# A change to a kernel

A Trainium2 kernel in Tile for eight cores. Each change is traced through the code before it is run; then its result is given, and at the end why.

## The inputs

From the reference program:

~~~python
kernel_name = 'mk_adj_resnorm_d1_adj_r2_368dfd'
_drawn_inputs = setup_float32
def setup_float32(seed: int=0):
    np.random.seed(seed)
    _w = jnp.asarray
    def _rec_inputs():
        import jax
        import jax.numpy as jnp
        _gk = jax.random.key(0)
        x = -0.0005963 + 1.001 * jax.random.normal(jax.random.fold_in(_gk, 1), (2048, 256), jnp.float32)
        _a = jax.random.bernoulli(jax.random.fold_in(_gk, 2), 0.0078125, (2048, 2048))
        _a = jnp.logical_or(_a, jnp.swapaxes(_a, -1, -2))
        _a = jnp.logical_or(_a, jnp.eye(2048, dtype=bool))
        _af = _a.astype(jnp.float32)
        adj = _af
        return (x, adj)
    x, adj = _rec_inputs()
    def _L0_gnn_setup():
        import jax, jax.numpy as jnp
        import numpy as np
        N = 3072
        D_IN = 256
        D_OUT = 256
        DENSITY = 0.005
        key = jax.random.key(0)
        ks = jax.random.split(key, 12)
        x = jax.random.normal(ks[0], (N, D_IN), dtype=jnp.float32)
        adj_a = (jax.random.uniform(ks[1], (N, N)) < DENSITY).astype(jnp.float32)
        adj_b = (jax.random.uniform(ks[2], (N, N)) < DENSITY).astype(jnp.float32)
        W_sa = jax.random.normal(ks[3], (D_IN, D_OUT), dtype=jnp.float32) * (1.414 / np.sqrt(D_IN + D_OUT))
        a_sa = jax.random.normal(ks[4], (1, 2 * D_OUT), dtype=jnp.float32) * (1.414 / np.sqrt(1 + 2 * D_OUT))
        stdv = 1.0 / np.sqrt(D_OUT)
        W_gcnb = jax.random.uniform(ks[5], (D_IN, D_OUT), minval=-stdv, maxval=stdv, dtype=jnp.float32)
        b_gcnb = jax.random.uniform(ks[6], (D_OUT,), minval=-stdv, maxval=stdv, dtype=jnp.float32)
        s = 1.0 / np.sqrt(2 * D_IN)
        Wa = jax.random.uniform(ks[7], (1, 2 * D_IN), minval=-s, maxval=s, dtype=jnp.float32)
        ba = jax.random.uniform(ks[8], (1,), minval=-s, maxval=s, dtype=jnp.float32)
        Wb = jax.random.uniform(ks[9], (1, 2 * D_IN), minval=-s, maxval=s, dtype=jnp.float32)
        bb = jax.random.uniform(ks[10], (1,), minval=-s, maxval=s, dtype=jnp.float32)
        return {'x': x, 'adj_a': adj_a, 'adj_b': adj_b, 'W_sa': W_sa, 'a_sa': a_sa, 'W_gcnb': W_gcnb, 'b_gcnb': b_gcnb, 'Wa': Wa, 'ba': ba, 'Wb': Wb, 'bb': bb}
    _L0_gnn_all = _L0_gnn_setup()
    _L0_gnn_in = {k: v for k, v in _L0_gnn_all.items() if k in ('W_sa', 'a_sa', 'W_gcnb', 'b_gcnb', 'Wa', 'ba', 'Wb', 'bb')}
    del _L0_gnn_all
    return {'x': x, 'adj': adj, 'L0_gnn_W_sa': _L0_gnn_in['W_sa'], 'L0_gnn_a_sa': _L0_gnn_in['a_sa'], 'L0_gnn_W_gcnb': _L0_gnn_in['W_gcnb'], 'L0_gnn_b_gcnb': _L0_gnn_in['b_gcnb'], 'L0_gnn_Wa': _L0_gnn_in['Wa'], 'L0_gnn_ba': _L0_gnn_in['ba'], 'L0_gnn_Wb': _L0_gnn_in['Wb'], 'L0_gnn_bb': _L0_gnn_in['bb']}
def setup_float32(seed=0):
    import zlib
    import numpy as np
    out = dict(_drawn_inputs(seed))
    spreads = {}
    factors = {'L0_gnn_a_sa': 5.401, 'L0_gnn_b_gcnb': 8.0, 'L0_gnn_Wa': 4.394}
    for name, (base, spread) in spreads.items():
        noise = np.random.default_rng([zlib.crc32(name.encode()), seed]).standard_normal(out[name].shape)
        drawn = base * np.exp(spread * noise) if base else spread * noise
        out[name] = jnp.asarray(drawn.astype(out[name].dtype))
    for name, factor in factors.items():
        out[name] = (out[name] * factor).astype(out[name].dtype)
    return out
def setup_inputs():
    return {k: jnp.asarray(v).astype(jnp.bfloat16) for k, v in setup_float32(0).items()}
~~~

## The kernel

This version passes the check below.

~~~python
import math
import concourse.bass as bass
import concourse.tile as tile
from concourse import mybir
from concourse.libnrt import ArmIdentity
from concourse.masks import make_identity
from concourse.replica_groups import get_dma_mask_from_physical, logical_to_physical_core_id
BF = mybir.dt.bfloat16
F32 = mybir.dt.float32
ACT = mybir.ActivationFunctionType
ALU = mybir.AluOpType
AX = mybir.AxisListType
P = 128
N = 2048
D = 256
R = 256
NT = N // P
NODE = 128
NWARM = 10
def input_shard_spec():
    return {"adj": (("core_a", "core_b", "hbm"), None)}
def kernel(tc, ins, outs):
    nc = tc.nc
    x, adj = ins["x"], ins["adj"]
    W_sa, a_sa = ins["L0_gnn_W_sa"], ins["L0_gnn_a_sa"]
    W_g, b_g = ins["L0_gnn_W_gcnb"], ins["L0_gnn_b_gcnb"]
    Wa, ba, Wb, bb = (ins["L0_gnn_" + k] for k in ("Wa", "ba", "Wb", "bb"))
    out = outs[0]
    PE, V, S, G = nc.tensor, nc.vector, nc.scalar, nc.gpsimd
    def mm(o, l, r, start=False, stop=False):
        PE.matmul(o, lhsT=l, rhs=r, start=start, stop=stop, skip_group_check=True)
    with (
        tc.sbuf_pool(name="sb", bufs=1) as sb,
        tc.psum_pool(name="ps", bufs=1) as ps,
        tc.manual_schedule(),
    ):
        wsa = sb.tile([P, 2, D], BF, name="wsa")
        acol = sb.tile([P, 4], BF, name="acol")
        arow = sb.tile([1, 2 * D], BF, name="arow")
        xown = sb.tile([P, 2, D], BF, name="xown")
        x_sb = sb.tile([P, NT, D], BF, name="x_sb")
        adj_sb = sb.tile([P, 2, N], BF, name="adj_sb")
        wgx = sb.tile([P, 2, D + 2], BF, name="wgx")
        brow = sb.tile([P, 2], BF, name="brow")
        bbc = sb.tile([P, D], BF, name="bbc")
        vb = sb.tile([P, 2, D], F32, name="vb")
        half = sb.tile([P, 1], F32, name="half")
        wab = sb.tile([P, 2, 2], BF, name="wab")
        wxl = sb.tile([P, 2, 2], BF, name="wxl")
        wcol = sb.tile([P, 2, 4], BF, name="wcol")
        slp = sb.tile([P, 2, 2], BF, name="slp")
        ident = sb.tile([P, P], BF, name="ident")
        ones = sb.tile([P, R], BF, name="ones")
        mhalf = sb.tile([P, 2], F32, name="mhalf")
        lneps = sb.tile([P, 1], F32, name="lneps")
        every = [sb.tile([P, 7, D], BF, name=f"every{t}") for t in range(2)]
        mine = [sb.tile([P, D], BF, name=f"mine{t}") for t in range(2)]
        st = sb.tile([P, 2, 9], F32, name="st")
        junk = sb.tile([P, 1], F32, name="junk")
        sro = sb.tile([P, 2], F32, name="sro")
        srg = sb.tile([P, 8, 2], F32, name="srg")
        def load_x(eng, lo, hi):
            eng.dma_start(out=x_sb[:, lo:hi, :], in_=x[P * lo : P * hi, :].rearrange("(t p) d -> p t d", p=P))
        def load_adj(eng, q):
            eng.dma_start(
                out=adj_sb[:, :, 512 * q : 512 * q + 512],
                in_=adj[:, 512 * q : 512 * q + 512].rearrange("(t p) j -> p t j", t=2),
            )
        nc.sync.dma_start(out=wsa[:], in_=W_sa.rearrange("(c p) d -> p c d", p=P))
        load_adj(nc.sync, 0)
        nc.sync.dma_start(out=arow[:], in_=a_sa[:, :])
        pid = S.partition_id()
        S.dma_start(out=xown[:], in_=x[bass.ds(pid * R, R), :].rearrange("(t p) d -> p t d", t=2))
        load_x(nc.sync, 0, 4)
        load_adj(nc.sync, 1)
        load_adj(nc.sync, 2)
        load_x(nc.sync, 4, 8)
        load_x(nc.sync, 8, 12)
        V.memset(ones[:], 1.0)
        V.memset(brow[:], 0.0)
        make_identity(nc, ident[:])
        G.memset(mhalf[:], -0.5)
        G.memset(half[:], 0.5)
        G.memset(lneps[:], math.log(1e-5))
        S.activation(junk[:], lneps[:], ACT.Exp)
        for t in range(2):
            V.memset(every[t][:], 0.0)
        V.memset(st[:, :, 6:8], 0.0)
        V.memset(st[:, :, 8:9], 4e-5 * D)
        pm = ps.tile([P, 512], F32, name="pm")
        psl = ps.tile([P, 512], F32, name="psl")
        pT = ps.tile([P, 2, R], F32, name="pT")
        pP = [ps.tile([P, 512], F32, name=f"pP{c}") for c in range(2)]
        def tr_tile(dt, name):
            return ps.tile([P, 1024 if dt == BF else 512], dt, name=name, tag="tr", bufs=3)
        adjT = sb.tile([P, NT, R], BF, name="adjT")
        e1 = sb.tile([P, NT, R], BF, name="e1")
        dm = sb.tile([P, NT, R], BF, name="dm")
        e2 = sb.tile([P, NT, R], BF, name="e2")
        xd = sb.tile([P, NT, D], BF, name="xd")
        dj = sb.tile([P, NT], F32, name="dj")
        djb = sb.tile([P, NT], BF, name="djb")
        xTo = sb.tile([P, 2, R], BF, name="xTo")
        eps = sb.tile([P, 2], F32, name="eps")
        wsaT = sb.tile([P, 2, D], BF, name="wsaT")
        Tb = sb.tile([P, 2, R], BF, name="Tb")
        gate = sb.tile([P, 2, 4], F32, name="gate")
        v1 = sb.tile([P, 2, D], F32, name="v1")
        Pb = sb.tile([P, 2, R], BF, name="Pb")
        rs = sb.tile([P, 2], F32, name="rs")
        x2 = sb.tile([P, 2, D], BF, name="x2")
        mv = sb.tile([P, 2, 2], F32, name="mv")
        rstd = sb.tile([P, 2], F32, name="rstd")
        z = [sb.tile([P, D], F32, name=f"z{t}") for t in range(2)]
        th = [sb.tile([P, D], BF, name=f"th{t}") for t in range(2)]
        y = [sb.tile([P, D], BF, name=f"y{t}") for t in range(2)]
        pas = {}
        def warm(n):
            for _ in range(n):
                mm(pP[1][:, 0:R], ones[:, 0:P], ones[:], start=True, stop=True)
        def nsr(j):
            return srg[:, j // 2, j % 2 : j % 2 + 1]
        def scaled_x(eng, lo, hi):
            for j in range(lo, hi):
                eng.tensor_scalar(xd[:, j, :], x_sb[:, j, :], dj[:, j : j + 1], 0.0, op0=ALU.mult, op1=ALU.add)
        def adj_transposes(q, lo=0, hi=4, into=None):
            dst = tr_tile(BF, f"pa{q}")[:] if into is None else into
            for u in range(lo, hi):
                pas[4 * q + u] = dst
                j = 4 * q + u
                for t in range(2):
                    PE.transpose(
                        dst[:, u * R + t * P : u * R + t * P + P], adj_sb[:, t, j * P : j * P + P], ident[:]
                    )
        def adj_evac(q, copy, lo=0, hi=4):
            copy(adjT[:, 4 * q + lo : 4 * q + hi, :].rearrange("p t i -> p (t i)"), pas[4 * q + lo][:, R * lo : R * hi])
        def t_mms(q, lo=0, hi=4):
            for j in range(4 * q + lo, 4 * q + hi):
                for c in range(2):
                    mm(pT[:, c, :], x_sb[:, j, c * P : c * P + P], adjT[:, j, :],
                       start=j == 0 and c == 0, stop=j == NT - 1)
        def rowsums(q, t):
            for j in range(4 * q, 4 * q + 4):
                mm(pm[:, t : t + 1], e2[:, j, t * P : t * P + P], djb[:, j : j + 1],
                   start=j == 0 and t == 0, stop=j == NT - 1)
        def p_mms(q, lo=0, hi=R, cs=(0, 1), tiles=range(4)):
            for j in (4 * q + u for u in tiles):
                for c in cs:
                    mm(pP[c][:, lo:hi], xd[:, j, c * P : c * P + P], e2[:, j, lo:hi],
                       start=j == 0, stop=j == NT - 1)
        def exps(q, lo=0, hi=4):
            for j in range(4 * q + lo, 4 * q + hi):
                S.activation(e1[:, j, :], psl[:, 0:R], ACT.Exp, bias=nsr(j))
        def masks(q):
            js = slice(4 * q, 4 * q + 4)
            V.tensor_scalar(dm[:, js, :], adjT[:, js, :], 0.0, None, op0=ALU.not_equal)
        def mins(q, by_half=False, hs=(0, 1)):
            for h in hs:
                if by_half:
                    w = (slice(None), slice(4 * q, 4 * q + 4), slice(P * h, P * h + P))
                else:
                    w = (slice(None), slice(4 * q + 2 * h, 4 * q + 2 * h + 2), slice(None))
                V.tensor_tensor(e2[w], e1[w], dm[w], op=ALU.min)
        with tc.collective(replica_groups=[list(range(8))], shared_outs=[srg[:]], sems=1) as cc:
            for o, src in enumerate((ba, bb)):
                G.dma_start(out=brow[0:1, o : o + 1], in_=src.rearrange("(o d) -> o d", o=1))
            warm(NWARM)
            ptw = tr_tile(BF, "ptw")
            for dc in range(2):
                for kc in range(2):
                    PE.transpose(
                        ptw[:, dc * D + kc * P : dc * D + kc * P + P], wsa[:, kc, dc * P : dc * P + P], ident[:]
                    )
            V.tensor_copy(wsaT[:].rearrange("p a b -> p (a b)"), ptw[:, 0:512])
            adj_transposes(0, 0, 2)
            pac = pm[:, 8:12]
            for c in range(4):
                mm(pac[:, c : c + 1], arow[:, P * c : P * c + P], ones[0:1, 0:1], start=c == 0, stop=True)
            V.tensor_copy(acol[:], pac)
            adj_evac(0, S.copy, 0, 2)
            pxo = [tr_tile(BF, "pxo"), pP[0][:].bitcast(BF)]
            for kc in range(2):
                for t in range(2):
                    PE.transpose(pxo[kc][:, t * P : t * P + P], xown[:, t, kc * P : kc * P + P], ident[:])
            pw = pm[:, 16:20].rearrange("p (k s) -> p k s", k=2)
            for kc in range(2):
                for dc in range(2):
                    mm(pw[:, kc, :], wsaT[:, dc, kc * P : kc * P + P],
                       acol[:].rearrange("p (s c) -> p c s", s=2)[:, dc, :],
                       start=kc == 0 and dc == 0, stop=dc == 1)
            V.tensor_copy(xTo[:, 0, :], pxo[0][:, 0:R])
            V.tensor_scalar(wcol[:, :, 0:2], pw, -0.99, None, op0=ALU.mult)
            V.tensor_copy(xTo[:, 1, :], pxo[1][:, 0:R])
            V.scalar_tensor_tensor(
                wcol[:, :, 2:4], in0=pw, scalar=-0.99, in1=wcol[:, :, 0:2], op0=ALU.mult, op1=ALU.subtract
            )
            adj_transposes(0, 2, 4, into=tr_tile(BF, "pa0b")[:])
            adj_evac(0, S.copy, 2, 4)
            t_mms(0, 0, 1)
            psc = pm[:, 32:36].rearrange("p (t s) -> p t s", t=2)
            for t in range(2):
                for k, (kc, v) in enumerate(((0, 0), (1, 0), (0, 2), (1, 2))):
                    mm(psc[:, t, :], xTo[:, kc, t * P : t * P + P], wcol[:, kc, v : v + 2],
                       start=t == 0 and k == 0, stop=k == 3)
            V.tensor_copy(sro[:], psc[:, :, 1])
            V.memset(adj_sb[:, 0, 1536:1537], 0.0)
            t_mms(0, 1, 2)
            inc = cc.remote_dma_broadcast_einops(srg[:], sro[:], remote_sem=cc.sems[0], repeat="R p f -> S p R f")
            load_adj(nc.sync, 3)
            load_x(nc.sync, 12, 16)
            nc.sync.dma_start(out=wgx[:, :, 0:D], in_=W_g.rearrange("(c p) d -> p c d", p=P))
            nc.sync.dma_start(out=bbc[:], in_=b_g.rearrange("(o d) -> o d", o=1).to_broadcast([P, D]))
            with nc.allow_non_contiguous_dma(reason="small columns"):
                for g, w in enumerate((Wa, Wb)):
                    cols = w.rearrange("o (c p) -> p (o c)", p=P)
                    nc.sync.dma_start(out=wab[:, :, g], in_=cols[:, 0:2])
                    nc.sync.dma_start(out=wxl[:, :, g], in_=cols[:, 2:4])
            cc.wait_inc(cc.sems[0], inc, acquire=[srg[:]])
        with tc.collective(replica_groups=[list(range(8))], shared_outs=[every[0][:], every[1][:]], sems=4) as cc:
            V.tensor_copy(slp[:, :, 0], psc[:, :, 0])
            V.tensor_tensor(slp[:, :, 1], psc[:, :, 0], slp[:, :, 0], op=ALU.subtract)
            S.activation(eps[:], psc[:, :, 0], ACT.Exp, bias=lneps[:], scale=-0.01 / 0.99)
            adj_transposes(1)
            adj_evac(1, V.tensor_copy)
            for t in range(2):
                for v in range(2):
                    mm(psl[:, t * P : t * P + P], slp[:, t, v : v + 1].to_broadcast([P, P]), ident[:],
                       start=t == 0 and v == 0, stop=v == 1)
            adj_transposes(2)
            t_mms(0, 2, 4)
            S.activation(dj[:], srg[:].rearrange("p a b -> p (a b)"), ACT.Exp, scale=0.01 / 0.99)
            G.tensor_copy(djb[:], dj[:])
            scaled_x(G, 0, 14)
            G.tensor_copy(wgx[:, :, D : D + 2], wab[:])
            exps(0)
            adj_evac(2, V.tensor_copy)
            masks(0)
            masks(1)
            t_mms(1)
            mins(0)
            exps(1)
            masks(2)
            t_mms(2)
            adj_transposes(3)
            mins(1, hs=(0,))
            adj_evac(3, V.tensor_copy)
            mins(1, hs=(1,))
            exps(2)
            p_mms(0)
            for t in range(2):
                rowsums(0, t)
            masks(3)
            t_mms(3)
            mins(2)
            scaled_x(V, 14, 16)
            p_mms(1)
            for t in range(2):
                rowsums(1, t)
            exps(3, 0, 2)
            exps(3, 2, 4)
            S.copy(Tb[:], pT[:])
            V.tensor_scalar(x2[:], xown[:], 2.0, None, op0=ALU.mult)
            mins(3, by_half=True)
            pv = [tr_tile(F32, f"pv{t}") for t in range(2)]
            def value_mms(t):
                ts = slice(t * P, t * P + P)
                mm(pv[t][:, D : D + 2], ones[:, 0:P], brow[:], start=True)
                for c in range(2):
                    mm(pv[t][:, D : D + 2], xTo[:, c, ts], wxl[:, c, :])
                for c in range(2):
                    mm(pv[t][:, 0 : D + 2], Tb[:, c, ts], wgx[:, c, :], stop=c == 1)
            def gates(t):
                S.activation(gate[:, t, 0:2], pv[t][:, D : D + 2], ACT.Tanh, scale=0.5)
            def value_bias(t):
                V.tensor_tensor(vb[:, t, :], pv[t][:, 0:D], bbc[:], op=ALU.add)
            def value_gate(t):
                S.activation(gate[:, t, 0:2], gate[:, t, 0:2], ACT.Identity, bias=half[:], scale=0.5)
            def value_scale(t):
                S.activation(v1[:, t, :], vb[:, t, :], ACT.Copy, scale=gate[:, t, 1:2])
            rowsums(2, 0)
            p_mms(2, 0, P)
            value_mms(0)
            gates(0)
            rowsums(3, 0)
            p_mms(3, 0, P)
            value_mms(1)
            pu = [tr_tile(F32, "pu0"), pT[:].rearrange("p a b -> p (a b)")]
            def evac_p(t, c, eng):
                ts = slice(t * P, t * P + P)
                eng(Pb[:, c, ts], pP[c][:, ts])
            def rs_add(t):
                V.tensor_add(rs[:, t : t + 1], pm[:, t : t + 1], eps[:, t : t + 1])
            def rs_inv(t):
                V.reciprocal(rs[:, t : t + 1], rs[:, t : t + 1])
            def rs_gate(t):
                V.tensor_mul(rs[:, t : t + 1], rs[:, t : t + 1], gate[:, t, 0:1])
            def u_mms(t):
                for c in range(2):
                    mm(pu[t][:, 0:D], Pb[:, c, t * P : t * P + P], wsa[:, c, :], start=c == 0, stop=c == 1)
            def gated(t):
                V.scalar_tensor_tensor(
                    z[t][:], in0=pu[t][:, 0:D], scalar=rs[:, t : t + 1], in1=v1[:, t, :], op0=ALU.mult, op1=ALU.add
                )
                S.activation(th[t][:], z[t][:], ACT.Tanh, scale=0.5)
            def norm_y(t):
                V.tensor_tensor(y[t][:], th[t][:], x2[:, t, :], op=ALU.add)
            def norm_rstd(t):
                V.bn_aggr(mv[:, t, :], st[:, t, :])
                if t == 0:
                    G.tensor_tensor(rstd[:, 0:1], mv[:, 0, 1:2], mhalf[:, 0:1], op=ALU.pow)
                else:
                    S.activation(rstd[:, 1:2], mv[:, 1, 1:2], ACT.Abs_reciprocal_sqrt)
            def norm_out(t):
                V.tensor_scalar(
                    mine[t][:], y[t][:], mv[:, t, 0:1], rstd[:, t : t + 1], op0=ALU.subtract, op1=ALU.mult
                )
            def send(t):
                for arm in tc.SwitchCoreId([mybir.EngineType.Pool], n=NODE):
                    rank = arm.logical % 8
                    base = arm.logical - rank
                    if rank == 0:
                        if t == 0:
                            cc.wait_entry_barrier(synchronizes=[every[0][:], every[1][:]])
                        incs = 0
                        for r in range(1, 8):
                            m = get_dma_mask_from_physical(logical_to_physical_core_id(base + r), arm.pa.phys)
                            incs += m.bit_count()
                        cc.wait_inc(cc.sems[t], incs, acquire=[every[t][:]])
                    else:
                        dst = ArmIdentity(logical_to_physical_core_id(base), n=NODE)
                        m = get_dma_mask_from_physical(arm.pa.phys, dst.pa.phys)
                        cc.remote_dma(
                            every[t][:, rank - 1, :], mine[t][:], remote_sem=cc.sems[t], local_sem=cc.sems[2 + t],
                            pid=dst.pa.pnc, routing_id=dst.pa.rid, dma_engine_mask=m,
                        )
            def sends_done():
                for arm in tc.SwitchCoreId([mybir.EngineType.Pool], n=NODE):
                    rank = arm.logical % 8
                    if rank:
                        dst = logical_to_physical_core_id(arm.logical - rank)
                        m = get_dma_mask_from_physical(arm.pa.phys, dst)
                        for t in range(2):
                            cc.wait_inc(cc.sems[2 + t], m.bit_count(), acquire_for_writing=[mine[t][:]])
            value_gate(0)
            rs_add(0)
            value_bias(0)
            rs_inv(0)
            evac_p(0, 0, V.tensor_copy)
            evac_p(0, 1, S.copy)
            rs_gate(0)
            value_scale(0)
            rowsums(2, 1)
            rowsums(3, 1)
            u_mms(0)
            value_bias(1)
            gates(1)
            value_gate(1)
            p_mms(2, P, R)
            gated(0)
            value_scale(1)
            rs_add(1)
            p_mms(3, P, R, cs=(0,))
            p_mms(3, P, R, cs=(1,))
            rs_inv(1)
            evac_p(1, 0, V.tensor_copy)
            norm_y(0)
            evac_p(1, 1, S.copy)
            rs_gate(1)
            u_mms(1)
            V.bn_stats(st[:, 0, 0:6], y[0][:])
            norm_rstd(0)
            gated(1)
            norm_out(0)
            norm_y(1)
            send(0)
            V.bn_stats(st[:, 1, 0:6], y[1][:])
            norm_rstd(1)
            norm_out(1)
            send(1)
            sent = G.memset(junk[:], 0.0)
            sends_done()
        oview = out.rearrange("(r t p) d -> t p r d", t=2, p=P)
        for t in range(2):
            nc.sync.dma_start(out=oview[t, :, 0, :], in_=mine[t][:])
        stores = [nc.sync.dma_start(out=oview[t, :, 1:8, :], in_=every[t][:]) for t in range(2)]
        tc.add_manual_dep(stores[0].ins, sent.ins.name,
            mybir.DependencyInfo(mybir.DependencyClass.Sync, mybir.DependencyReason.DATA), reason="sends first")
~~~

## The check

Each version is built for the chip and then run in the instruction-level simulator with its race detector on. The run must end, and the outputs must be finite and agree with the reference within bounds. A version can fail by a data race, a semaphore race, a deadlock, NaN or inf, wrong values, a read of memory that it has not written, or a refusal by the build. The simulator fills memory that was never written with NaN and refuses most reads of bytes that still belong to an earlier tile. Tile gives a tile its slot at its first write; tiles of one tag take their slots in the order in which the code first writes them, while other ready work may be reordered; a deadlock over slots is found when the kernel is built.

## Change 1, to the kernel above

~~~diff
--- before.py
+++ after.py
@@ -45,8 +45,7 @@
         bbc = sb.tile([P, D], BF, name="bbc")
         vb = sb.tile([P, 2, D], F32, name="vb")
         half = sb.tile([P, 1], F32, name="half")
-        wab = sb.tile([P, 2, 2], BF, name="wab")
-        wxl = sb.tile([P, 2, 2], BF, name="wxl")
+        wc = sb.tile([P, 2, 4], BF, name="wc")
         wcol = sb.tile([P, 2, 4], BF, name="wcol")
         slp = sb.tile([P, 2, 2], BF, name="slp")
         ident = sb.tile([P, P], BF, name="ident")
@@ -59,6 +58,7 @@
         junk = sb.tile([P, 1], F32, name="junk")
         sro = sb.tile([P, 2], F32, name="sro")
         srg = sb.tile([P, 8, 2], F32, name="srg")
+        dhg = [sb.tile([P, 8, D + 2], BF, name=f"dhg{t}") for t in range(2)]
         def load_x(eng, lo, hi):
             eng.dma_start(out=x_sb[:, lo:hi, :], in_=x[P * lo : P * hi, :].rearrange("(t p) d -> p t d", p=P))
         def load_adj(eng, q):
@@ -90,23 +90,21 @@
         pm = ps.tile([P, 512], F32, name="pm")
         psl = ps.tile([P, 512], F32, name="psl")
         pT = ps.tile([P, 2, R], F32, name="pT")
-        pP = [ps.tile([P, 512], F32, name=f"pP{c}") for c in range(2)]
+        pz = [ps.tile([P, 512], F32, name=f"pz{t}") for t in range(2)]
         def tr_tile(dt, name):
             return ps.tile([P, 1024 if dt == BF else 512], dt, name=name, tag="tr", bufs=3)
         adjT = sb.tile([P, NT, R], BF, name="adjT")
         e1 = sb.tile([P, NT, R], BF, name="e1")
         dm = sb.tile([P, NT, R], BF, name="dm")
         e2 = sb.tile([P, NT, R], BF, name="e2")
-        xd = sb.tile([P, NT, D], BF, name="xd")
-        dj = sb.tile([P, NT], F32, name="dj")
-        djb = sb.tile([P, NT], BF, name="djb")
+        down = sb.tile([P, 2], F32, name="down")
+        dho = [sb.tile([P, D + 2], BF, name=f"dho{t}") for t in range(2)]
         xTo = sb.tile([P, 2, R], BF, name="xTo")
         eps = sb.tile([P, 2], F32, name="eps")
         wsaT = sb.tile([P, 2, D], BF, name="wsaT")
         Tb = sb.tile([P, 2, R], BF, name="Tb")
         gate = sb.tile([P, 2, 4], F32, name="gate")
         v1 = sb.tile([P, 2, D], F32, name="v1")
-        Pb = sb.tile([P, 2, R], BF, name="Pb")
         rs = sb.tile([P, 2], F32, name="rs")
         x2 = sb.tile([P, 2, D], BF, name="x2")
         mv = sb.tile([P, 2, 2], F32, name="mv")
@@ -117,12 +115,9 @@
         pas = {}
         def warm(n):
             for _ in range(n):
-                mm(pP[1][:, 0:R], ones[:, 0:P], ones[:], start=True, stop=True)
+                mm(pz[1][:, 0:R], ones[:, 0:P], ones[:], start=True, stop=True)
         def nsr(j):
             return srg[:, j // 2, j % 2 : j % 2 + 1]
-        def scaled_x(eng, lo, hi):
-            for j in range(lo, hi):
-                eng.tensor_scalar(xd[:, j, :], x_sb[:, j, :], dj[:, j : j + 1], 0.0, op0=ALU.mult, op1=ALU.add)
         def adj_transposes(q, lo=0, hi=4, into=None):
             dst = tr_tile(BF, f"pa{q}")[:] if into is None else into
             for u in range(lo, hi):
@@ -139,29 +134,27 @@
                 for c in range(2):
                     mm(pT[:, c, :], x_sb[:, j, c * P : c * P + P], adjT[:, j, :],
                        start=j == 0 and c == 0, stop=j == NT - 1)
-        def rowsums(q, t):
-            for j in range(4 * q, 4 * q + 4):
-                mm(pm[:, t : t + 1], e2[:, j, t * P : t * P + P], djb[:, j : j + 1],
-                   start=j == 0 and t == 0, stop=j == NT - 1)
-        def p_mms(q, lo=0, hi=R, cs=(0, 1), tiles=range(4)):
-            for j in (4 * q + u for u in tiles):
-                for c in cs:
-                    mm(pP[c][:, lo:hi], xd[:, j, c * P : c * P + P], e2[:, j, lo:hi],
-                       start=j == 0, stop=j == NT - 1)
-        def exps(q, lo=0, hi=4):
-            for j in range(4 * q + lo, 4 * q + hi):
+        def p_mms(t, par, qs=range(4)):
+            for j in (4 * q + 2 * u + par for q in qs for u in range(2)):
+                mm(pz[t][:, 0 : D + 1], e2[:, j, t * P : t * P + P], dhg[par][:, j // 2, 0 : D + 1],
+                   start=j == 0, stop=j == NT - 1)
+        def exps(par, qs):
+            for j in (4 * q + 2 * u + par for q in qs for u in range(2)):
                 S.activation(e1[:, j, :], psl[:, 0:R], ACT.Exp, bias=nsr(j))
         def masks(q):
             js = slice(4 * q, 4 * q + 4)
             V.tensor_scalar(dm[:, js, :], adjT[:, js, :], 0.0, None, op0=ALU.not_equal)
-        def mins(q, by_half=False, hs=(0, 1)):
-            for h in hs:
-                if by_half:
-                    w = (slice(None), slice(4 * q, 4 * q + 4), slice(P * h, P * h + P))
-                else:
-                    w = (slice(None), slice(4 * q + 2 * h, 4 * q + 2 * h + 2), slice(None))
-                V.tensor_tensor(e2[w], e1[w], dm[w], op=ALU.min)
-        with tc.collective(replica_groups=[list(range(8))], shared_outs=[srg[:]], sems=1) as cc:
+        def mins(par, q):
+            w = (slice(None), slice(4 * q + par, 4 * q + 4, 2), slice(None))
+            V.tensor_tensor(e2[w], e1[w], dm[w], op=ALU.min)
+        def own_rows(t):
+            S.activation(dho[t][:, 0:D], pz[1][:, t * D : t * D + D], ACT.Copy, scale=down[:, t : t + 1])
+            G.tensor_copy(dho[t][:, D : D + 2], down[:, t : t + 1].to_broadcast([P, 2]))
+        def spread(t):
+            return cc.remote_dma_broadcast_einops(
+                dhg[t][:], dho[t][:], remote_sem=cc.sems[1 + t], repeat="R p f -> S p R f"
+            )
+        with tc.collective(replica_groups=[list(range(8))], shared_outs=[srg[:], dhg[0][:], dhg[1][:]], sems=3) as cc:
             for o, src in enumerate((ba, bb)):
                 G.dma_start(out=brow[0:1, o : o + 1], in_=src.rearrange("(o d) -> o d", o=1))
             warm(NWARM)
@@ -178,7 +171,7 @@
                 mm(pac[:, c : c + 1], arow[:, P * c : P * c + P], ones[0:1, 0:1], start=c == 0, stop=True)
             V.tensor_copy(acol[:], pac)
             adj_evac(0, S.copy, 0, 2)
-            pxo = [tr_tile(BF, "pxo"), pP[0][:].bitcast(BF)]
+            pxo = [tr_tile(BF, "pxo"), pz[0][:].bitcast(BF)]
             for kc in range(2):
                 for t in range(2):
                     PE.transpose(pxo[kc][:, t * P : t * P + P], xown[:, t, kc * P : kc * P + P], ident[:])
@@ -208,65 +201,62 @@
             inc = cc.remote_dma_broadcast_einops(srg[:], sro[:], remote_sem=cc.sems[0], repeat="R p f -> S p R f")
             load_adj(nc.sync, 3)
             load_x(nc.sync, 12, 16)
+            with nc.allow_non_contiguous_dma(reason="small columns"):
+                for g, w in enumerate((Wa, Wb)):
+                    nc.sync.dma_start(out=wc[:, g, :], in_=w.rearrange("o (c p) -> p (o c)", p=P))
             nc.sync.dma_start(out=wgx[:, :, 0:D], in_=W_g.rearrange("(c p) d -> p c d", p=P))
             nc.sync.dma_start(out=bbc[:], in_=b_g.rearrange("(o d) -> o d", o=1).to_broadcast([P, D]))
-            with nc.allow_non_contiguous_dma(reason="small columns"):
-                for g, w in enumerate((Wa, Wb)):
-                    cols = w.rearrange("o (c p) -> p (o c)", p=P)
-                    nc.sync.dma_start(out=wab[:, :, g], in_=cols[:, 0:2])
-                    nc.sync.dma_start(out=wxl[:, :, g], in_=cols[:, 2:4])
-            cc.wait_inc(cc.sems[0], inc, acquire=[srg[:]])
-        with tc.collective(replica_groups=[list(range(8))], shared_outs=[every[0][:], every[1][:]], sems=4) as cc:
             V.tensor_copy(slp[:, :, 0], psc[:, :, 0])
             V.tensor_tensor(slp[:, :, 1], psc[:, :, 0], slp[:, :, 0], op=ALU.subtract)
-            S.activation(eps[:], psc[:, :, 0], ACT.Exp, bias=lneps[:], scale=-0.01 / 0.99)
+            S.activation(down[:], psc[:, :, 1], ACT.Exp, scale=0.01 / 0.99)
+            for t in range(2):
+                for kc in range(2):
+                    mm(pz[1][:, t * D : t * D + D], xTo[:, kc, t * P : t * P + P], wsa[:, kc, :],
+                       start=t == 0 and kc == 0, stop=kc == 1)
+            own_rows(0)
+            incs = [inc, spread(0)]
             adj_transposes(1)
             adj_evac(1, V.tensor_copy)
             for t in range(2):
                 for v in range(2):
                     mm(psl[:, t * P : t * P + P], slp[:, t, v : v + 1].to_broadcast([P, P]), ident[:],
                        start=t == 0 and v == 0, stop=v == 1)
+            S.activation(eps[:], psc[:, :, 0], ACT.Exp, bias=lneps[:], scale=-0.01 / 0.99)
+            own_rows(1)
+            incs.append(spread(1))
+            for sem, n, buf in zip(cc.sems, incs, (srg, dhg[0], dhg[1])):
+                cc.wait_inc(sem, n, acquire=[buf[:]])
+        with tc.collective(replica_groups=[list(range(8))], shared_outs=[every[0][:], every[1][:]], sems=4) as cc:
             adj_transposes(2)
+            adj_evac(2, V.tensor_copy)
             t_mms(0, 2, 4)
-            S.activation(dj[:], srg[:].rearrange("p a b -> p (a b)"), ACT.Exp, scale=0.01 / 0.99)
-            G.tensor_copy(djb[:], dj[:])
-            scaled_x(G, 0, 14)
-            G.tensor_copy(wgx[:, :, D : D + 2], wab[:])
-            exps(0)
-            adj_evac(2, V.tensor_copy)
+            exps(0, range(4))
+            t_mms(1)
+            adj_transposes(3)
+            t_mms(2)
+            G.tensor_copy(wgx[:, :, D : D + 2], wc[:, :, 0:2].rearrange("p g c -> p c g"))
             masks(0)
             masks(1)
-            t_mms(1)
-            mins(0)
-            exps(1)
+            mins(0, 0)
+            mins(0, 1)
             masks(2)
-            t_mms(2)
-            adj_transposes(3)
-            mins(1, hs=(0,))
             adj_evac(3, V.tensor_copy)
-            mins(1, hs=(1,))
-            exps(2)
-            p_mms(0)
-            for t in range(2):
-                rowsums(0, t)
+            t_mms(3)
+            mins(0, 2)
             masks(3)
-            t_mms(3)
-            mins(2)
-            scaled_x(V, 14, 16)
-            p_mms(1)
-            for t in range(2):
-                rowsums(1, t)
-            exps(3, 0, 2)
-            exps(3, 2, 4)
-            S.copy(Tb[:], pT[:])
+            mins(0, 3)
+            exps(1, range(4))
+            for q in range(4):
+                mins(1, q)
+                if q == 2:
+                    V.tensor_copy(Tb[:].rearrange("p a b -> p (a b)"), pT[:].rearrange("p a b -> p (a b)"))
             V.tensor_scalar(x2[:], xown[:], 2.0, None, op0=ALU.mult)
-            mins(3, by_half=True)
             pv = [tr_tile(F32, f"pv{t}") for t in range(2)]
             def value_mms(t):
                 ts = slice(t * P, t * P + P)
                 mm(pv[t][:, D : D + 2], ones[:, 0:P], brow[:], start=True)
                 for c in range(2):
-                    mm(pv[t][:, D : D + 2], xTo[:, c, ts], wxl[:, c, :])
+                    mm(pv[t][:, D : D + 2], xTo[:, c, ts], wc[:, :, 2 + c])
                 for c in range(2):
                     mm(pv[t][:, 0 : D + 2], Tb[:, c, ts], wgx[:, c, :], stop=c == 1)
             def gates(t):
@@ -277,29 +267,21 @@
                 S.activation(gate[:, t, 0:2], gate[:, t, 0:2], ACT.Identity, bias=half[:], scale=0.5)
             def value_scale(t):
                 S.activation(v1[:, t, :], vb[:, t, :], ACT.Copy, scale=gate[:, t, 1:2])
-            rowsums(2, 0)
-            p_mms(2, 0, P)
+            p_mms(0, 0)
             value_mms(0)
-            gates(0)
-            rowsums(3, 0)
-            p_mms(3, 0, P)
             value_mms(1)
-            pu = [tr_tile(F32, "pu0"), pT[:].rearrange("p a b -> p (a b)")]
-            def evac_p(t, c, eng):
-                ts = slice(t * P, t * P + P)
-                eng(Pb[:, c, ts], pP[c][:, ts])
+            p_mms(0, 1)
+            p_mms(1, 0)
+            p_mms(1, 1)
             def rs_add(t):
-                V.tensor_add(rs[:, t : t + 1], pm[:, t : t + 1], eps[:, t : t + 1])
+                V.tensor_add(rs[:, t : t + 1], pz[t][:, D : D + 1], eps[:, t : t + 1])
             def rs_inv(t):
                 V.reciprocal(rs[:, t : t + 1], rs[:, t : t + 1])
             def rs_gate(t):
                 V.tensor_mul(rs[:, t : t + 1], rs[:, t : t + 1], gate[:, t, 0:1])
-            def u_mms(t):
-                for c in range(2):
-                    mm(pu[t][:, 0:D], Pb[:, c, t * P : t * P + P], wsa[:, c, :], start=c == 0, stop=c == 1)
             def gated(t):
                 V.scalar_tensor_tensor(
-                    z[t][:], in0=pu[t][:, 0:D], scalar=rs[:, t : t + 1], in1=v1[:, t, :], op0=ALU.mult, op1=ALU.add
+                    z[t][:], in0=pz[t][:, 0:D], scalar=rs[:, t : t + 1], in1=v1[:, t, :], op0=ALU.mult, op1=ALU.add
                 )
                 S.activation(th[t][:], z[t][:], ACT.Tanh, scale=0.5)
             def norm_y(t):
@@ -341,38 +323,25 @@
                         m = get_dma_mask_from_physical(arm.pa.phys, dst)
                         for t in range(2):
                             cc.wait_inc(cc.sems[2 + t], m.bit_count(), acquire_for_writing=[mine[t][:]])
-            value_gate(0)
+            for t in range(2):
+                gates(t)
+                value_gate(t)
+                value_bias(t)
+                value_scale(t)
             rs_add(0)
-            value_bias(0)
             rs_inv(0)
-            evac_p(0, 0, V.tensor_copy)
-            evac_p(0, 1, S.copy)
             rs_gate(0)
-            value_scale(0)
-            rowsums(2, 1)
-            rowsums(3, 1)
-            u_mms(0)
-            value_bias(1)
-            gates(1)
-            value_gate(1)
-            p_mms(2, P, R)
             gated(0)
-            value_scale(1)
-            rs_add(1)
-            p_mms(3, P, R, cs=(0,))
-            p_mms(3, P, R, cs=(1,))
-            rs_inv(1)
-            evac_p(1, 0, V.tensor_copy)
             norm_y(0)
-            evac_p(1, 1, S.copy)
-            rs_gate(1)
-            u_mms(1)
             V.bn_stats(st[:, 0, 0:6], y[0][:])
             norm_rstd(0)
+            norm_out(0)
+            send(0)
+            rs_add(1)
+            rs_inv(1)
+            rs_gate(1)
             gated(1)
-            norm_out(0)
             norm_y(1)
-            send(0)
             V.bn_stats(st[:, 1, 0:6], y[1][:])
             norm_rstd(1)
             norm_out(1)
~~~

### Trace

1. The hunks, in diff order:
- `wab` and `wxl` become `wc` [P,2,4], with index order g then c.
- `dhg[0..1]` [P,8,258] BF is added as a remote target.
- `pP[c]` becomes `pz[t]`, still two banks. `xd`, `dj`, `djb` and `Pb` go; `down` and `dho[0..1]` come.
- `scaled_x` and `rowsums` go. `p_mms`, `exps` and `mins` go by parity. `own_rows` and `spread` are new.
- Collective one has three shared outs and `sems=3`.
- `pxo[1]` aliases `pz[0]`; `warm` writes `pz[1]`.
- Three broadcasts and three waits run in collective one, with `adj_transposes(1)` and the `psl` matmuls moved in.
- Collective two is reordered. `pu` and `u_mms` go, and `gated` and `rs_add` read `pz`.
- The tail is reordered; sends and stores are unchanged.

2. Algebra. The old result was (sum over j of `xd[j]`ᵀ·`e2[j]`)ᵀ·`wsa`, with `xd` = x·dj. The new one forms h = x·W_sa on the owner, scales by `down`, and sums `e2`ᵀ·`dhg`. By linearity these are equal. `down` is `exp(psc[:,:,1]*0.01/0.99)`, and `sro` was copied from `psc[:, :, 1]`, so it is the owner's part of the old `dj`. The owner's matmul uses `xTo[:, kc, t*P..]` as lhsT and `wsa[:, kc, :]` as rhs, which gives nodes × D summed over kc. It is the right product.

3. Does `dhg[par][:, j // 2, ...]` match source tile j? Core r owns rows 256r on, as two tiles, so j = 2r + t. For j=0: par 0, slot 0. For j=7: par 1, slot 3. For j=15: par 1, slot 7. `nsr(j)` uses the same split on `srg`, filled by the same einops pattern. It matches.

4. Do the parity loops cover all j? `p_mms(t,0)` runs j=0,2,4,...,14 and `p_mms(t,1)` runs 1,3,...,15. Start falls at j=0, the first issued; stop at 15, the last. `mins(par,q)` slices `4*q+par : 4*q+4 : 2`: for q=2, par=1 that is 9 and 11. `exps(1)` writes 1,3,...,15. Every `e2[j]` is written once.

5. Bank `pz[1]`. `warm` writes 0:256. Then the own-row product writes 0:256 for t=0 and 256:512 for t=1, with start only at t=0, kc=0. By the Trainium skill's PSUM page, that start clears the bits of the whole 2 KiB bank in the written quadrants, so t=1, kc=0 overwrites and kc=1 adds. `own_rows` reads both halves on ScalarE before `p_mms(1,0)` is written in the code, so the tracked write-after-read holds the j=0 matmul. That matmul clears the bank again; 257 columns fit in 512.

6. Bank `pz[0]`. `pxo[1]` is a BF view of it, evacuated by `V.tensor_copy(xTo[:, 1, :], pxo[1][:, 0:R])`. The next user is `p_mms(0,0)` with start at j=0. The stale transpose bytes are overwritten in columns 0:257, and nothing reads beyond column 256. Closed.

7. Does `pm` suffer from losing `rowsums`? `psc` stays at 32:36 and is read by `sro`, `slp`, `down` and `eps`. No later matmul enters `pm`, so the late `eps` reads intact values.

8. Tag `tr`, three slots. First writes: ptw(0), pa0(1), pxo(2), pa0b(0), pa1(1), pa2(2), pa3(0), pv0(1), pv1(2). pa1 needs pa0 evacuated by `adj_evac(0, S.copy, 0, 2)`; pa2 needs `xTo[:, 0, :]` copied; pa3 needs pa0b evacuated; pv0 and pv1 need `adj_evac(1)` and `adj_evac(2)`. Each evacuation precedes the new write in the code and waits on nothing after it. PE issues `adj_transposes(3)` before `t_mms(2)`; V reaches `adj_evac(3)` after `mins(0,1)`, which needs only `exps(0)` and masks. No cycle. Banks: pm, psl, pT, two pz and three tr make eight.

9. Could the exchange form a cycle? Pool runs the `srg` broadcast, the copy into `dho[0]`, `spread(0)`, the copy into `dho[1]`, `spread(1)`, then three waits. The sends need `down`, `pz[1]` and local copies; none depends on a received byte. Every core can issue all three sends before it waits. V's `adj_evac(1)`, PE's `psl` matmuls and S's `eps` are local too.

10. Semaphores. `zip(cc.sems, incs, ...)` pairs sems[0] with the `srg` increment, sems[1] with `spread(0)` and sems[2] with `spread(1)`. `spread(t)` names `cc.sems[1 + t]`. Each semaphore counts the transfers into one buffer, as the skill's DMA page asks when several transfers are in flight. `dhg` has no local writer, so an early remote arrival overwrites nothing; both buffers are in `shared_outs`. How the collective raises its entry signal is not printed.

11. Are all sent bytes written? `dho[t][:, 0:D]` comes from ScalarE and `D:D+2` from GpSimd; together 258 columns, 516 bytes. The sources are never rewritten, so a late outgoing read is safe. `acquire=[buf[:]]` covers the matmul reads of `dhg`.

12. Operand rules. GpSimd copies `down` from SBUF, not PSUM. ScalarE reads `pz[1]` with an fp32 [P,1] scale. `gated` has one PSUM input, `pz[t]`; `v1` and `rs` are in SBUF. `rs_add` has one PSUM input too. The matmul rhs `wc[:, :, 2 + c]` is [P,2] with step 4, inside the row. 257 moving columns are within 512.

13. Column meaning. Old `wxl[:, c, g]` was column 2+c of weight g; new `wc[:, g, 2+c]` is the same. `wgx[:, c, D+g]` gets `wc[:, g, c]` through `"p g c -> p c g"`. The DMA gives 4 columns from 512 values into `wc[:, g, :]`. Correct.

14. `Tb` is copied at q == 2 in the last mins loop; `t_mms(3)` stands earlier, so all 16 tiles are in `pT`. `value_mms` follows. The gates then read `pv`, written and stopped. `rs_add` reads column 256 of `pz[t]`, the sum of `down` over the masked weights, plus `eps`; the same denominator as before.

15. SBUF: `dhg` 8256 plus `dho` 1032 bytes replace `xd` 8192 plus `Pb` 1024; growth is negligible. Rounding moves from `xd`, `djb` and `Pb` to `dho`, all bf16, so the error is of like size.

16. Weighing: no fault was found. The riskiest access is the remote write into `dhg` read by `p_mms`; `cc.wait_inc(sem, n, acquire=[buf[:]])` on a semaphore of its own closes it. What remains open is the unprinted helper's handling of three broadcasts in one collective. The forecast is a pass.

Verdict before the run: it passes the check (chance of passing: 77 in 100).

### Result

The version passed the check.

## Why change 1 passed

A near version read memory that it had not written, or went out of bounds:

~~~text
concourse.bass_interp.WorkerFailure: Worker process crashed during simulation: 1 (exit code 1), 2 (exit code 1), 3 (exit code 1), 4 (exit code 1), 5 (exit code 1), 6 (exit code 1), 7 (exit code 1), 8 (exit code 1)
Worker 1 raised RuntimeError: Attempt to read data for sbuf tensor adjT_160 (id: 34) accessed memory that's uninitialized
(The other workers' errors are in this exception's `raised`, and on stderr.)
~~~

From that version to this one:

~~~diff
--- before.py
+++ after.py
@@ -235,13 +235,12 @@
             adj_transposes(3)
             t_mms(2)
-            t_mms(3)
             G.tensor_copy(wgx[:, :, D : D + 2], wc[:, :, 0:2].rearrange("p g c -> p c g"))
             masks(0)
             masks(1)
-            t_mms(1)
             mins(0, 0)
             mins(0, 1)
             masks(2)
             adj_evac(3, V.tensor_copy)
+            t_mms(3)
             mins(0, 2)
             masks(3)
~~~

What the near version broke was the order in which `adjT` is filled and read. In the version that passed, `adj_evac(1, V.tensor_copy)` stands ahead of `t_mms(1)`, `adj_evac(2, V.tensor_copy)` ahead of `t_mms(2)`, and `adj_evac(3, V.tensor_copy)` stands ahead of `t_mms(3)`. Each tile 4q to 4q+3 of `adjT` is thus written in the code before a matmul reads it.

The near version puts `t_mms(3)` straight after `t_mms(2)`, while `adj_evac(3, V.tensor_copy)` comes only after `masks(2)`. Tile takes dependencies from the traced order, so a read traced before its write gets no wait on that write. The matmul over `adjT[:, 12, :]` to `adjT[:, 15, :]` then reads bytes with no earlier writer, and the message names `adjT_160` as uninitialized. The message names the tensor but not the instruction; in the code `t_mms(3)` is the only reader of `adjT` that stands before the write of its tiles. The near version also calls `t_mms(1)` twice, once before `adj_transposes(3)` and once after `masks(1)`. That would add tiles 4 to 7 to `pT` twice, a fault of values that the repair also removes; it cannot give this message, since `adj_evac(1, V.tensor_copy)` stands before both calls.

The new exchange holds too: `dhg[t]` has its own semaphore, `cc.sems[1 + t]`, and `acquire=[buf[:]]` makes the `p_mms` reads wait for its count.

On a chip. No chip run of this version is shown, and a pass in the simulator leaves that open.

The trace in hindsight. The trace never closed the `adjT` order that the near version broke. Step 14 places `t_mms(3)` before the `Tb` copy, but does not set it after `adj_evac(3, V.tensor_copy)`. Steps 10 and 11 carried the verdict, on the exchange.

Step 9 is loose in "then three waits": as called here, `cc.wait_inc` declares a coming count and does not itself hold an engine. The later `dhg` and `srg` readers wait. Step 1 makes the same slip in "three waits run". Step 9's finding that no send needs a received byte stands.

Steps 10 and 16 left the collective's entry signal and helper unprinted; the simulator pass settles those for this run only.

To carry over. When matmuls are moved earlier in Tile code, check that the evacuation writing each tile they read still stands before them in the code, since a read traced before its write gets no wait on it.
